# A change to a kernel

A Trainium2 kernel in Tile. Each change is traced through the code before it is run; then its result is given, and at the end why.

## The inputs

From the reference program:

~~~python
kernel_name = 'mk_conv_preact_d4_conv_nchw48_dd09d2'
~~~

The reference program's inputs, by name, type and shape:

~~~text
x: float32 [4, 48, 256, 256]
L0_conv_qkv_w: float32 [144, 48, 1, 1]
L0_conv_dw_w: float32 [144, 1, 3, 3]
L0_conv_proj_w: float32 [48, 48, 1, 1]
L0_conv_temperature: float32 [1, 1, 1]
L1_conv_W1: float32 [48, 16]
L1_conv_b1: float32 [16]
L1_conv_gamma: float32 [8]
L1_conv_beta: float32 [8]
L1_conv_dw_w: float32 [8, 1, 3, 3]
L1_conv_dw_b: float32 [8]
L1_conv_pw_w: float32 [8, 8, 1, 1]
L1_conv_pw_b: float32 [8]
L1_conv_W2: float32 [8, 48]
L1_conv_b2: float32 [48]
L2_conv_down_w: float32 [48, 48, 5]
L2_conv_down_b: float32 [48]
L2_conv_right_w: float32 [48, 48, 5]
L2_conv_right_b: float32 [48]
L2_conv_left_w: float32 [48, 48, 5]
L2_conv_left_b: float32 [48]
L3_conv_down_w: float32 [48, 48, 5]
L3_conv_down_b: float32 [48]
L3_conv_right_w: float32 [48, 48, 5]
L3_conv_right_b: float32 [48]
L3_conv_left_w: float32 [48, 48, 5]
L3_conv_left_b: float32 [48]
~~~

## The kernel

This version passes the check below. Parts that the changes do not touch are left out, as marked.

~~~python
from contextlib import ExitStack
import numpy as np
import concourse.bass as bass
import concourse.tile as tile
from concourse import mybir
from concourse._compat import with_exitstack
F32 = mybir.dt.float32
AF = mybir.ActivationFunctionType
ALU = mybir.AluOpType
AX = mybir.AxisListType
PSUM = bass.MemoryType.PSUM
DRAM = bass.MemoryType.DRAM
B, C, H, W = 4, 48, 256, 256
G = 16
P = 96
# ... lines 16 to 21 stand in the diff
GN_EPS = 1e-5
LN_EPS = 1e-5
def _constants():
    i = np.arange(128)
    p = np.arange(P)
    group = lambda x: (x % C) // 3
    parts = {
        "ident": np.eye(128),
        "mean6": np.pad((group(p)[:, None] == group(p)[None]) / 6.0, ((0, 32), (0, 0))),
        "mean8": (i[:, None] // F == i[None] // F) / float(F),
        "ones": np.ones((128, 128)),
        "half": np.pad((p[:, None] // C == np.arange(2)[None]).astype(float), ((0, 32), (0, 0))),
        "part": np.stack(
            [i < C, (i >= C) & (i < P), i >= P, (i < 16) | (i >= 112), (i >= 16) & (i < 112)], 1
        ).astype(float),
        "sel": np.pad((np.arange(C)[:, None] == np.arange(3 * 128)[None] % C).astype(float), ((0, 80), (0, 0))),
        "avg24": np.concatenate(
            [(group(128 * m + i)[:, None] == group(np.arange(C))[None]) / 24.0 for m in range(3)], 1
        ),
        "of_group": np.pad((p[:, None] == 3 * np.arange(G)[None]).astype(float), ((0, 32), (0, 0))),
    }
    at, n = {}, 0
    for k, v in parts.items():
        at[k] = (n, n + v.shape[1])
        n += v.shape[1]
    return at, np.ascontiguousarray(np.concatenate(list(parts.values()), 1).astype(np.float32))
class Coefs:
    def __init__(self, nc, pool, at, cst):
        self.nc, self.at = nc, at
        self.t = pool.tile([128, cst.shape[1]], F32, tag="cst", name="cst")
        nc.sync.dma_start(self.t, cst)
        self.eps = pool.tile([128, 1], F32, tag="eps", name="eps")
        nc.gpsimd.memset(self.eps, GN_EPS)
    def __getitem__(self, key):
# ... lines 56 to 67 stand in the diff
            pg = psum.tile([P, 1], F32, tag="small", name="pg")
            nc.tensor.matmul(pg, lhsT=self[mean, P], rhs=mv[:, 0:1], start=True, stop=True)
            nc.vector.tensor_copy(m, pg)
            nc.vector.tensor_sub(d, mv[:, 0:1], m)
            nc.vector.tensor_mul(d, d, d)
            nc.vector.tensor_add(d, d, mv[:, 1:2])
        def stds():
            pv = psum.tile([P, 1], F32, tag="small", name="pv")
            nc.tensor.matmul(pv, lhsT=self[mean, P], rhs=d, start=True, stop=True)
            nc.scalar.activation(s, pv, AF.Sqrt, bias=self.eps[:P])
            nc.vector.reciprocal(out[:, 0:1], s)
            nc.vector.scalar_tensor_tensor(out[:, 1:2], m, -1.0, out[:, 0:1], ALU.mult, ALU.mult)
        return [means, stds]
def ahead(items, load, work):
    items = list(items)
    loaded = load(items[0])
    for i, item in enumerate(items):
        now = loaded
        if i + 1 < len(items):
# ... lines 87 to 111 stand in the diff
        for h in range(2):
            p0 = h * HW // 2 + i * n_st
            nc.sync.dma_start(t[h * C : (h + 1) * C], x[b * C : (b + 1) * C, p0 : p0 + n_st])
        def add():
            for c in range(4):
                nc.vector.bn_stats(stat[b][:, i * 4 + c, :], t[:, c * 512 : (c + 1) * 512])
# ... lines 118 to 124 stand in the diff
    nc.sync.dma_start(wqk_sb, wqk)
    wd = wp.tile([P, 3, 3, P], F32, tag="wd", name="wd")
# ... lines 127 to 152 stand in the diff
    wv_sb = wp.tile([C, 2 * 128], F32, tag="wv", name="wv_sb")
    nc.sync.dma_start(wv_sb, wv)
    dwv_sb = wp.tile([C, 9], F32, tag="dwv", name="dwv_sb")
    nc.sync.dma_start(dwv_sb, dwv)
    proj_sb = wp.tile([C, C], F32, tag="proj", name="proj_sb")
# ... lines 158 to 270 stand in the diff
        def keep_tap(tx):
            nc.vector.tensor_copy(pj[:, tx], held["out"])
        def ring_rows():
            out = small([128, 4, P], "prow")
            for s in range(2):
                for q in range(2):
                    for tx in range(3):
                        nc.tensor.matmul(
                            out[:, 2 * s + q, :],
                            lhsT=ends[:, s, 128 * q + tx : 128 * q + tx + 128],
                            rhs=(w0[:, tx, 2], w1[:, tx, 0])[s],
                            start=tx == 0,
                            stop=tx == 2,
                        )
            held["out"] = out
        def ring_cols():
            out = small([128, 4, P], "pcol")
            for s, tx in enumerate((2, 0)):
                at, up = cols[:, s, 1:129], cols[:, s, 0:128]
                for i, todo in enumerate(
                    (((at, wc[:, s, 0]), (up, w1[:, tx, 0])), ((up, wc[:, s, 1]), (at, w0[:, tx, 2])))
                ):
                    for j, (lhsT, rhs) in enumerate(todo):
                        nc.tensor.matmul(out[:, 2 * s + i, :], lhsT=lhsT, rhs=rhs, start=j == 0, stop=j == 1)
            held["out"] = out
        def ring_ends():
            out = small([1, 4, P], "pend")
            for s, tx in enumerate((2, 0)):
                for i, rhs in enumerate((wc[:, s, 1], w1[:, tx, 0])):
                    nc.tensor.matmul(out[:, 2 * s + i, :], lhsT=cols[:, s, 128:129], rhs=rhs, start=True, stop=True)
            held["out"] = out
        ring = []
        def keep_ring(n):
            pos = one.tile([n, 4, P], F32, tag=f"pos{len(ring)}", name="pos")
            neg = one.tile([n, 4, P], F32, tag=f"neg{len(ring)}", name="neg")
            nc.vector.tensor_copy(pos, held["out"])
            nc.vector.tensor_scalar_mul(neg, pos, -1.0)
            ring.append((pos, neg))
        def total():
# ... lines 310 to 316 stand in the diff
            for i, (lhsT, rhs) in enumerate(todo):
                nc.tensor.matmul(out, lhsT=lhsT, rhs=rhs, start=i == 0, stop=i == len(todo) - 1)
            held["out"] = out
        def diagonal():
            g = held["g"] = one.tile([P, P], F32, tag="gs", name="gs")
            nc.vector.tensor_copy(g, held["out"])
            dg = held["dg"] = one.tile([P, P], F32, tag="dg", name="dg")
            nc.vector.tensor_mul(dg, g, k["ident", P][:, :P])
        def norms():
            held["out"] = small([C, P], "pr")
            nc.tensor.matmul(held["out"], lhsT=k["ones", P][:, :C], rhs=held["dg"], start=True, stop=True)
        def soft():
            norm = one.tile([C, P], F32, tag="norm", name="norm")
            nc.vector.tensor_scalar_max(norm, held["out"], 1e-24)
            nc.scalar.activation(norm, norm, AF.Sqrt)
            nc.vector.reciprocal(norm, norm)
            qn = one.tile([C, C], F32, tag="qn", name="qn")
            nc.vector.tensor_mul(qn, norm[:, 0:C], k["ident", C][:, :C])
            rq = one.tile([C, 1], F32, tag="rq", name="rq")
            nc.vector.reduce_sum(rq, qn, axis=AX.X)
            lg = held["lg"] = one.tile([C, C], F32, tag="lg", name="lg")
            nc.vector.tensor_mul(lg, held["g"][:C, C:P], norm[:, C:P])
            nc.vector.tensor_scalar(lg, lg, rq, temp_sb, ALU.mult, ALU.mult)
            mx = one.tile([C, 1], F32, tag="mx", name="mx")
            nc.vector.reduce_max(mx, lg, axis=AX.X)
            nc.vector.tensor_scalar_mul(mx, mx, -1.0)
            nc.scalar.activation(lg, lg, AF.Exp, bias=mx)
            den = one.tile([C, 1], F32, tag="den", name="den")
            nc.vector.reduce_sum(den, lg, axis=AX.X)
            nc.vector.reciprocal(den, den)
            nc.vector.tensor_scalar_mul(lg, lg, den)
        def project():
            held["out"] = small([C, C], "pproj")
            nc.tensor.matmul(held["out"], lhsT=held["lg"], rhs=proj_sb, start=True, stop=True)
        def keep_project():
            pa = held["pa"] = one.tile([C, 9, C], F32, tag="pa", name="pa")
            for t in range(9):
                nc.vector.tensor_scalar_mul(pa[:, t, :], held["out"], dwv_sb[:, t : t + 1])
        def taps(i):
            out = small([128, 3, 3, C], "pw")
# ... lines 357 to 359 left out
        def weights(i):
            py = one.tile([128, 3, 3, C], F32, tag="py", name="py")
            nc.vector.tensor_copy(py, held["out"])
            w = yp.tile([128, 3, 2, C], F32, tag=f"wy{b}_{i}", name=f"wy{b}_{i}")
            part = k["part", 128]
            def put(o, dy, which, more=False):
                at = part[:, which : which + 1]
                if more:
                    nc.vector.scalar_tensor_tensor(w[:, :, o], py[:, dy], at, w[:, :, o], ALU.mult, ALU.add)
                else:
                    nc.vector.tensor_scalar_mul(w[:, :, o], py[:, dy], at)
            if i == 0:
                put(0, 1, 0)
                put(0, 2, 1, True)
                put(0, 0, 2, True)
                put(1, 0, 0)
                put(1, 1, 1, True)
            else:
                put(0, 0, 3)
                put(1, 2, 4)
            wy[b, i] = w
        pieces = []
        for tx in range(3):
            pieces += [lambda tx=tx: by_tap(tx), lambda tx=tx: keep_tap(tx)]
        for make, n in ((ring_rows, 128), (ring_cols, 128), (ring_ends, 1)):
            pieces += [make, lambda n=n: keep_ring(n)]
        pieces += [total, diagonal, norms, soft, project, keep_project]
# ... lines 387 to 398 stand in the diff
        g1.append(yp.tile([128, 2], F32, tag=f"g1_{b}", name="g1"))
        g2.append(yp.tile([128, 2], F32, tag=f"g2_{b}", name="g2"))
        g = coef[b]
        nc.sync.dma_start(g1[b][0:P], g)
        nc.sync.dma_start(g1[b][P:128], g[0:32])
        nc.sync.dma_start(g2[b][0:16], g[32:C])
        nc.sync.dma_start(g2[b][16:112], g)
        nc.sync.dma_start(g2[b][112:128], g[32:C])
    def load(it):
        b, n = it
        t = big.tile([128, 12, W], F32, tag="even", name="t", bufs=2)
        nc.sync.dma_start(t.rearrange("p m w -> p (m w)"), xc[b, n])
        return t[:, :M], t[:, M:]
    def norm(v, t, g, zero):
        nc.gpsimd.memset(v[:, :, 0:1], 0.0)
        nc.gpsimd.memset(v[:, :, W + 1 : W + 2], 0.0)
        nc.scalar.activation(v[:, :, 1 : W + 1], t, AF.Identity, bias=g[:, 1:2], scale=g[:, 0:1])
        for lo, hi, r in zero:
            nc.gpsimd.memset(v[lo:hi, r], 0.0)
    def normed(it, ts):
        b, n = it
        x1n = big.tile([128, M, W + 2], F32, tag="x1n", name="x1n")
        x2n = big.tile([128, 4, W + 2], F32, tag="x2n", name="x2n")
        norm(x1n, ts[0], g1[b], [(P, 128, 0)] if n == 0 else [])
        norm(
            x2n,
            ts[1],
            g2[b],
            [(0, 16, 0)] if n == 0 else [(64, 112, 3)] if n == NB - 1 else [],
        )
        return x1n, x2n
    items = [(b, n) for b in range(B) for n in range(NB)]
    ahead_ = {0: load(items[0])}
    ready = {0: normed(items[0], ahead_[0])}
    stats = {}
    ends = []
    unwritten = []
    def block(u):
        b, n = items[u]
        if n == 0:
            stats[b] = small_p.tile([P, NB * 4, 6], F32, tag="st", name="st")
        held = {}
        def full(c):
            if c == 0:
                if u + 1 < len(items):
                    ahead_[u + 1] = load(items[u + 1])
                while unwritten:
                    unwritten.pop(0)()
                held["ps"] = {}
                held["w"] = [wy[b, i].rearrange("p x r o -> p x (r o)") for i in range(2)]
            ps = (banks if c % 2 else spare).tile([P, 2, W], F32, tag="bank", name="py")
            held["ps"][c] = ps
            x1n = ready[u][0]
            for dx in range(3):
                nc.tensor.matmul(
                    ps, lhsT=held["w"][0][:, dx], rhs=x1n[:, 2 * c : 2 * c + 2, dx : dx + W], start=dx == 0, stop=False
                )
        def rest(q):
            x2n = ready[u][1]
            for dx in range(3):
                for s in range(2):
                    here = slice(64 * s, 64 * s + 64)
                    nc.tensor.matmul(
                        held["ps"][q + 2 * s],
                        lhsT=held["w"][1][here, dx],
                        rhs=x2n[here, 2 * q : 2 * q + 2, dx : dx + W],
# ... lines 465 to 467 left out
            if q == 0:
                held["y"] = big.tile([P, M, W], F32, tag="y", name="y", bufs=2)
# ... lines 470 to 472 left out
            for c in (q, q + 2):
                part = held["y"][:, 2 * c : 2 * c + 2, :]
                nc.vector.tensor_add(part, held["ps"][c], t1[:P, 2 * c : 2 * c + 2, :])
# ... lines 476 to 485 left out
            if n == NB - 1:
                mv = small_p.tile([P, 2], F32, tag="mv", name="mv")
# ... lines 488 to 491 left out
        for piece in block(u):
# ... lines 493 to 498 left out
    todo = [(u, q) for u in range(NB, len(items)) for q in range(2)]
# ... lines 500 to 512 left out
        for piece in tick(t, conv, not todo):
            piece()
def gated_layer(ctx, tc, banks, p_small, x1, x2r, w1, w2, dw, ends, pw, cols, b2, k, coef1, coef2):
    nc = tc.nc
    wp = ctx.enter_context(tc.tile_pool(name="t_w", bufs=1))
    tok = ctx.enter_context(tc.tile_pool(name="t_tok", bufs=1))
    feat = ctx.enter_context(tc.tile_pool(name="t_feat", bufs=2))
    res = ctx.enter_context(tc.tile_pool(name="t_res", bufs=1))
    NJ = H // (2 * R)
    T = W // 4
    CH = 2 * W
    NI = 6
    items = [(b, j) for b in range(B) for j in range(NJ)]
    quarter = [(0, 0), (1, 1), (3, 2), (4, 3), (1, 0), (2, 1), (4, 2), (5, 3)]
    w1_sb = wp.tile([128, 2, 8, 32], F32, tag="w1", name="w1_sb")
# ... lines 528 to 532 left out
    ends_sb = wp.tile([80, 128], F32, tag="ends", name="ends_sb")
# ... lines 534 to 536 left out
    col = wp.tile([128, 6], F32, tag="cols", name="col")
# ... lines 538 to 542 left out
    NN = 4
    n_sb = [wp.tile([128, 2, W + 2], F32, tag=f"n{i}", name=f"n{i}") for i in range(NN)]
    near = [wp.tile([2 * F, 2, W + 2], F32, tag=f"near{i}", name=f"near{i}") for i in range(NN)]
    shifted = [wp.tile([80, 2, W], F32, tag=f"nears{i}", name=f"nears{i}") for i in range(2)]
# ... lines 547 to 556 left out
    for half in range(2):
        ps = p_small.tile([128, 1], F32, tag="small", name="pcsum")
        project(ps, half, lambda t: k["ones", 128][:, 0:1])
        nc.vector.tensor_copy(csum[:, half : half + 1], ps)
    scale, bias = {}, {}
    def strips(b):
        got = []
        for c in range(2):
            spread = feat.tile([P, G], F32, tag="spread", name="spread")
            nc.vector.tensor_scalar_mul(spread, k["of_group", P], coef1[b][:, c : c + 1])
            ps = p_small.tile([128, G], F32, tag="small", name="pstrip")
# ... lines 568 to 571 left out
        scale[b] = got[0]
        bias[b] = feat.tile([128, 2, G], F32, tag="bias", name="bias")
        for half in range(2):
# ... lines 575 to 577 left out
    toks, pairs, xts = {}, {}, {}
    h1s, h2s, ds, sqs, gs, xrs, ys, yrs, stats = {}, {}, {}, {}, {}, {}, {}, {}, {}
    def load(c):
        b, j = items[c]
        t = toks[c] = tok.tile([128, R, 4 * C], F32, tag="tok", name="tok")
        flat = x1[b].rearrange("c n -> (c n)")[j * 2 * R * W * C : (j + 1) * 2 * R * W * C]
        src = flat.rearrange("(k r t n) -> k t r n", k=2, r=R, t=T)
        for kk in range(2):
            nc.sync.dma_start(t[kk * T : (kk + 1) * T], src[kk])
    def relay(c):
        m = pairs[c] = tok.tile([128, 4, R, C], F32, tag="pairs", name="pairs")
# ... lines 589 to 591 left out
    def transposed(c, i):
        m = pairs[c].rearrange("p q r e -> p q (r e)")
        pt = banks.tile([128, 4, 128], F32, tag="bank", name="ptok")
        for q in range(4):
            nc.tensor.transpose(pt[:, q, :], m[:, q, 128 * i : 128 * i + 128], k["ident", 128])
        xt = feat.tile([128, CH], F32, tag="xt", name="xt", bufs=NI)
        xts[c, i] = xt
        if i % 2:
            nc.scalar.copy(xt, pt.rearrange("p q n -> p (q n)"))
        else:
            nc.vector.tensor_copy(xt, pt.rearrange("p q n -> p (q n)"))
    by_token = lambda t: t.rearrange("p (q k t) -> p k q t", q=4, k=2)
    def hidden(c, half):
        b, j = items[c]
        ph = banks.tile([128, CH], F32, tag="bank", name="ph")
        project(ph, half, lambda t: xts[c, t])
        h = feat.tile([128, CH], F32, tag=f"hid{half}", name="h")
        for kk in range(2):
            g = 2 * j + kk
            nc.scalar.activation(
# ... lines 612 to 614 left out
                bias=bias[b][:, half, g : g + 1],
                scale=scale[b][:, g : g + 1],
# ... lines 617 to 623 left out
    def centered(c):
        pm = banks.tile([128, CH], F32, tag="bank", name="pm")
        h2 = h2s.pop(c)
        nc.tensor.matmul(pm, lhsT=k["mean8", 128], rhs=h2, start=True, stop=True)
        d = ds[c] = feat.tile([128, CH], F32, tag="d", name="d")
        nc.vector.tensor_sub(d, h2, pm)
        sq = sqs[c] = feat.tile([128, CH], F32, tag="sq", name="sq", bufs=1)
        nc.gpsimd.tensor_mul(sq, d, d)
    def normed(c):
        b, j = items[c]
        pv = banks.tile([128, CH], F32, tag="bank", name="pvar")
        nc.tensor.matmul(pv, lhsT=k["mean8", 128], rhs=sqs.pop(c), start=True, stop=True)
        v = feat.tile([128, CH], F32, tag="v", name="v", bufs=1)
        nc.scalar.activation(v, pv, AF.Sqrt, bias=eps)
# ... lines 638 to 641 left out
        nc.scalar.activation(
# ... lines 643 to 645 left out
            bias=col[:, 3:4],
            scale=col[:, 2:3],
        )
        here, a, z = near[c % NN], slice(0, F), slice(F, 2 * F)
        top, last = n[0:F], n[128 - F : 128]
# ... lines 651 to 663 left out
    def gate(c):
        n = n_sb[c % NN]
        psp = banks.tile([128, 2, W], F32, tag="bank", name="psp")
# ... lines 667 to 669 left out
        pch = banks.tile([128, 2, W], F32, tag="bank", name="pch")
        nc.tensor.matmul(pch, lhsT=pw_sb, rhs=n[:, :, 1 : W + 1], start=True, stop=True)
        flat = lambda t: t.rearrange("p k w -> p (k w)")
        sp = feat.tile([128, CH], F32, tag="sp", name="sp")
        nc.scalar.activation(sp, flat(psp), AF.Identity, bias=col[:, 4:5])
# ... lines 675 to 677 left out
    def load_x(c, ip):
# ... lines 679 to 682 left out
        src = x1[b].rearrange("c (h w) -> c h w", w=W)[:, 2 * j * R : 2 * (j + 1) * R, :]
        src = src.rearrange("c (q i r) w -> i r c q w", i=2, r=2)
# ... lines 685 to 688 left out
        nc.scalar.activation(t, t, AF.Identity, bias=b2_sb)
    def output(c, ip, alone):
# ... lines 691 to 697 left out
        ps = []
        for q in range(4):
            p = banks.tile([P, 2, W], F32, tag="bank", name="pout")
            here = slice(32 * q, 32 * q + 32)
# ... lines 702 to 724 left out
        def write():
            for r in range(2):
                here = slice(r * C, (r + 1) * C)
# ... lines 728 to 732 left out
    after = []
    unwritten = []
    def finish(c, ip):
        b, j = items[c]
        flat = ys.pop((c, ip)).rearrange("p i a w -> p (i a w)")
        for i in range(4):
            nc.vector.bn_stats(stats[b][:, j * 8 + 4 * ip + i, :], flat[:, i * 512 : (i + 1) * 512])
        if ip and j == NJ - 1:
            mv = feat.tile([P, 2], F32, tag="mv1", name="mv1")
            nc.vector.bn_aggr(mv, stats.pop(b).rearrange("p a b -> p (a b)"))
            after.extend(k.group_norm_pieces(feat, p_small, mv, "mean6", coef2[b]))
    def tick(c, conv, alone):
        n, old = len(items), c - 2
        now, was, new = 0 <= c < n, 0 <= old < n, c + 1 < n
        def first():
# ... lines 748 to 759 left out
        def last():
# ... lines 761 to 806 left out
    got = []
    for pos in range(NPOS):
        lo = pos * C
# ... lines 810 to 815 left out
def scans(ctx, tc, x2r, out, wts, biases, dram, k, coef2, spare):
    nc = tc.nc
    pool = lambda name, bufs, **how: ctx.enter_context(
        tc.tile_pool(name=name, bufs=bufs, reuse_waits="tile", **how)
    )
    RING, SLOT, BIG = 3 * NPOS * 128, 4096, 3 * 4096
    big = [pool("c_big0", 1)]
    wp = pool("c_w", 2)
    work = pool("c_work", 1)
# ... lines 825 to 828 left out
    small = pool("c_ps", 1, space=PSUM)
    psum = pool("c_psum", 1, space=PSUM)
    pieces = pieces_of_lines()
    chunk = lambda m: slice(128 * m, 128 * m + 128)
    NBK = 8
# ... lines 834 to 843 left out
    for layer in range(2):
        b_sb.append(work.tile([128, 3, 3], F32, tag=f"b{layer}", name=f"b{layer}"))
# ... lines 846 to 854 left out
    def step(w, bias, old, new, inp, then=()):
        ps = [spare.tile([128, 512], F32, tag="bank", name="ps")[:, :128] for _ in range(2)]
        ps.append(psum.tile([128, 512], F32, tag="bank", name="ps")[:, :128])
        for n, (m, q) in enumerate(ORDER):
            here, there = slice(0, 128), slice(0, 128)
            if (m, q) == (0, 2):
                here, there = slice(B, 128), slice(0, 128 - B)
            if (m, q) == (2, 0):
                here, there = slice(0, 128 - B), slice(B, 128)
            first = n in (0, 2, 6)
            last = n in (4, 5, 8)
# ... lines 866 to 876 left out
        for piece in then:
            pin(piece())
    def spread(coefs, name):
        ps = small.tile([128, 3, 2 * B], F32, tag="small", name="pspread")
# ... lines 881 to 904 left out
    coefs = spread(coef2[:C].rearrange("p b s -> p (b s)"), "spread0")
    for layer in range(2):
        bias = b_sb[layer]
# ... lines 908 to 911 left out
        Rd = [dram.tile([128, RING], F32, tag=f"R{layer}_{a}", name="R") for a in range(32)]
        flat = lambda t: t.rearrange("p i m n -> p (i m n)")
        KEEP = 5
        def norms(t, x, al):
            got = []
            for m in range(3):
                for b in range(B):
                    def piece(m=m, b=b):
                        g = coefs[:, m, b]
                        dst = t[:, :, m].rearrange("p i (n g b) -> p i n g b", n=NBK, b=B)[:, :, :, :, b]
                        if layer == 0:
                            src = x.rearrange("p (m b i n a g) -> p m b i n a g", m=3, b=B, i=NPOS, n=NBK, a=4)
                            src = src[:, m, b, :, :, al]
                        else:
                            src = x.rearrange("p (m i n b g a) -> p m i n b g a", m=3, i=NPOS, n=NBK, g=4, b=B)
                            src = src[:, m, :, :, b, :, al]
# ... lines 928 to 931 left out
        def copy_rows(x, J):
            def pieces_of(m):
                got = {}
                def one(b):
                    if b == 0:
                        got["t"] = slot_of.take("xr")
                    src = x.rearrange("p (m b i a g) -> p m b i g a", m=3, b=B, a=4, g=4)[:, m, b]
# ... lines 939 to 949 left out
        D = {}
        D[0] = ring_tile("d")
        for piece in norms(D[0][0], xin, 0):
# ... lines 953 to 955 left out
        for a in range(32):
# ... lines 957 to 968 left out
            todo = []
            if a + 1 < 32:
                D[a + 1] = ring_tile("d")
                todo = norms(D[a + 1][0], xin if al < 3 else xnext[0], (al + 1) % 4)
# ... lines 973 to 989 left out
        last = work.tile([128, 3, 128], F32, tag="last", name="last")
# ... lines 991 to 1055 left out
        ready = {}
        R = {}
# ... lines 1058 to 1062 left out
        R[0] = ring_tile("r")
# ... lines 1064 to 1127 left out
        for t_ in reversed(range(32)):
            n, gl = t_ // 4, t_ % 4
            t, h = R.pop(t_)
            for j in reversed(range(NPOS)):
# ... lines 1132 to 1134 left out
                then = [stats.pop(0)] if stats else []
# ... lines 1136 to 1144 left out
                if layer == 1 and wl < NPOS and (wl % 2 == 0 or wc < 2):
                    to = 1 if wc < 2 else 2
                    for m in range(3):
                        here = slice(512 * wl, 512 * (wl + to))
                        nc.sync.dma_start(out[n, chunk(m), here], s[m][:, here])
# ... lines 1150 to 1152 left out
                if layer == 0 and wl % 16 == 0:
                    half = wl // 16
                    for m in range(3):
                        for b in range(B):
                            def stat(m=m, b=b, s=s, at=2 * n + half, half=half):
                                v = s[m].rearrange("p (q b e) -> p q b e", b=B, e=16)[:, :, b]
                                return nc.vector.bn_stats(parts[:, m, b, at, :], v[:, :, 8 * half : 8 * half + 8])
                            stats.append(stat)
                    if half == 0:
                        if n > 0:
                            write_Y(s, n, 0, 512)
                            written.append(n)
                        done.append(hs)
            give(h)
            look_ahead()
            while ring_of.free and min(R, default=t_) > 0:
                new = min(R, default=t_) - 1
                R[new] = ring_tile("r")
                nc.sync.dma_start(flat(R[new][0]), Rd[new])
        for f in stats:
            f()
        if layer == 0:
# ... lines 1175 to 1180 left out
            mv = work.tile([128, 3, B, 2], F32, tag="mv", name="mv")
            for m in range(3):
                for b in range(B):
                    nc.vector.bn_aggr(mv[:, m, b], parts[:, m, b].rearrange("p a b -> p (a b)"))
            mean = work.tile([C, 2 * B], F32, tag="mean", name="mean")
            av = k["avg24", 128].rearrange("p (m c) -> p m c", m=3)
            def average(src, dst, cols):
                ps = small.tile([C, B], F32, tag="small", name="pavg")
                for m in range(3):
                    nc.tensor.matmul(ps, lhsT=av[:, m], rhs=src[:, m], start=m == 0, stop=m == 2)
                return ps
            gc = work.tile([C, B, 2], F32, tag="gc", name="gc")
            nc.vector.tensor_copy(mean[:, :B], average(mv[:, :, :, 0], None, B))
            ps = small.tile([128, 3, B], F32, tag="small", name="pmean")
            for m in range(3):
                nc.tensor.matmul(ps[:, m], lhsT=k["sel", C][:, chunk(m)], rhs=mean[:, :B], start=True, stop=True)
            dev = work.tile([128, 3, B], F32, tag="dev", name="dev")
            nc.vector.tensor_sub(dev, mv[:, :, :, 0], ps)
            nc.vector.tensor_mul(dev, dev, dev)
            nc.vector.tensor_add(dev, dev, mv[:, :, :, 1])
            nc.scalar.activation(mean[:, B:], average(dev, None, B), AF.Sqrt, bias=k.eps[:C])
            nc.vector.reciprocal(gc[:, :, 0], mean[:, B:])
            nc.vector.scalar_tensor_tensor(gc[:, :, 1], mean[:, :B], -1.0, gc[:, :, 0], ALU.mult, ALU.mult)
            coefs = spread(gc.rearrange("p b s -> p (b s)"), "spread1")
@with_exitstack
def program(ctx, tc, a, out, at):
    nc = tc.nc
    const = ctx.enter_context(tc.tile_pool(name="const", bufs=1))
    dram = ctx.enter_context(tc.tile_pool(name="dram", bufs=1, space=DRAM))
    k = Coefs(nc, const, at, a["cst"])
    coefs = [
        [const.tile([P, 2], F32, tag=f"coef{layer}_{b}", name=f"coef{layer}_{b}") for b in range(B)]
        for layer in range(2)
    ]
    coef2 = const.tile([P, B, 2], F32, tag="coef2", name="coef2")
    spare = ctx.enter_context(tc.tile_pool(name="spare", bufs=2, space=PSUM))
    x1 = [dram.tile([C, HW], F32, tag=f"x1_{b}", name=f"x1_{b}") for b in range(B)]
    x2r = [dram.tile([8 * C, 8, 1024], F32, tag=f"x2r_{b}", name=f"x2r_{b}") for b in range(B)]
    def gated(ctx, tc, banks, p_small):
        names = ("w1", "w2", "dw", "ends", "pw", "cols", "b2")
# ... lines 1221 to 1227 stand in the diff
    for i in range(n):
        out[i, :, i, :] = m
    return out.reshape(n * m.shape[0], n * m.shape[1])
def _layout(v):
    v = {name: np.asarray(x) for name, x in v.items()}
    a = {"x": v["x"].reshape(B * C, HW)}
    xp = np.pad(v["x"], ((0, 0), (0, 0), (1, 1), (0, 0)))
    xc = np.zeros((B, NB, 128, 12, W), v["x"].dtype)
    for n in range(NB):
        every = lambda c, h, m: xp[:, c, h + 1 : h + 2 * m : 2]
        h0, t = n * R, xc[:, n]
        t[:, 0:C, 0:8] = every(slice(0, C), h0, 8)
        t[:, C:P, 0:8] = every(slice(0, C), h0 + 1, 8)
        t[:, P:128, 0:8] = every(slice(0, 32), h0 - 1, 8)
        for s, (before, past) in enumerate((((0, 16), (16, 64)), ((112, 128), (64, 112)))):
# ... lines 1243 to 1248 stand in the diff
    a["dwqk"] = dw[: 2 * C].reshape(2 * C, 3, 3).transpose(2, 1, 0).reshape(9, 2 * C)
    c = np.arange(C)
    a["wv"] = qkv[2 * C :][:, np.concatenate([c, c, c[:32], c[32:], c, c, c[32:]])]
    a["dwv"] = dw[2 * C :]
    a["projT"] = v["L0_conv_proj_w"].reshape(C, C).T
    a["temp"] = v["L0_conv_temperature"].reshape(1)
    W1, W2 = v["L1_conv_W1"], v["L1_conv_W2"]
    w1 = np.zeros((6 * 128, 2, 4, 4, F), W1.dtype)
    for r in range(R):
        w1[r * C : (r + 1) * C, :, r // 4, r % 4, :] = W1.reshape(C, 2, F)
    w1 = w1.reshape(6, 128, 2, 4, 32)
    quarter = [(0, 0), (1, 1), (3, 2), (4, 3), (1, 0), (2, 1), (4, 2), (5, 3)]
    a["w1"] = np.stack([w1[t, :, :, q, :] for t, q in quarter], 2)
    w2 = np.zeros((4, 2, 2, F, 2, 2, C), W2.dtype)
    tap = v["L1_conv_dw_w"].reshape(F, 3, 3)
    dw1 = np.zeros((R, F, 3, R, F), tap.dtype)
    near = np.zeros((80, R, F), tap.dtype)
    f = np.arange(F)
# ... lines 1267 to 1269 left out
    for r in range(R):
        for dy in range(3):
            if 0 <= r + dy - 1 < R:
                for dx in range(3):
                    dw1[r + dy - 1, f, dx, r, f] = tap[:, dy, dx]
    for dx in range(3):
        near[32 * dx + f, 0, f] = tap[:, 0, dx]
        near[32 * dx + F + f, R - 1, f] = tap[:, 2, dx]
    a["w2"] = w2.reshape(128, 2, P)
    a["dw"] = dw1.reshape(128, 3, 128)
    a["ends"] = near.reshape(80, 128)
    a["pw"] = _block_diag(v["L1_conv_pw_w"].reshape(F, F).T, G)
    one = np.stack(
# ... lines 1283 to 1292 left out
    a["cols"] = np.concatenate([one] * R, 0)
    a["b2"] = np.concatenate([v["L1_conv_b2"]] * 2).reshape(P, 1)
    f = np.arange(3 * 128)
    line = np.repeat(np.arange(3) * NPOS, 3 * 128) - NPOS + np.tile(f // C, 3)
    for layer in (2, 3):
        ws, bs = [], []
        for way in ("down", "right", "left"):
# ... lines 1300 to 1302 left out
            full = np.where(near, w[(f % C)[None], np.tile(f % C, 3)[:, None], np.clip(t, 0, 4)], 0)
            full = full.reshape(3, 3, 128, 3, 128)
            group = {(0, 2): 0, (2, 0): 2}
            ws.append(np.stack([full[group.get((m, q), 1), q, :, m] for m, q in ORDER], 1).reshape(128, 9 * 128))
            bs.append(np.tile(v[f"L{layer}_conv_{way}_b"], NPOS).reshape(3, 128).T)
        a[f"c{layer}w"] = np.stack(ws, 0).astype(np.float32)
        a[f"c{layer}b"] = np.stack(bs, 1).reshape(128, 9)
    return {name: np.ascontiguousarray(x) for name, x in a.items()}
def _in_order(out):
    out = out.reshape(8, NPOS, C, NPOS, 8, B, 4, 4)
    return np.ascontiguousarray(out.transpose(5, 2, 4, 7, 1, 0, 6, 3)).reshape(B, C, H, W)
def kernel(**inputs):
# ... lines 1315 to 1317 left out
    at, arrays["cst"] = _constants()
# ... lines 1319 to 1328 left out
~~~

## The check

Each version is built for the chip and then run in the instruction-level simulator with its race detector on. The run must end, and the outputs must be finite and agree with the reference within bounds. A version can fail by a data race, a semaphore race, a deadlock, NaN or inf, wrong values, a read of memory that it has not written, or a refusal by the build. The simulator fills memory that was never written with NaN and refuses most reads of bytes that still belong to an earlier tile. Tile gives a tile its slot at its first write; tiles of one tag take their slots in the order in which the code first writes them, while other ready work may be reordered; a deadlock over slots is found when the kernel is built.

## Change 1, to the kernel above

~~~diff
--- before.py
+++ after.py
@@ -16,6 +16,9 @@
 HW = H * W
 R = 16
 NB = H // R
+PH, PW = 16, 32
+HALO = PW + 4
+NPT = 4
 F = 8
 NPOS = 8
 ORDER = [(0, 0), (0, 1), (1, 1), (1, 0), (0, 2), (1, 2), (2, 1), (2, 0), (2, 2)]
@@ -56,12 +59,13 @@
         name, n = key
         lo, hi = self.at[name]
         return self.t[:n, lo:hi]
-    def group_norm(self, work, psum, mv, mean, out):
-        for piece in self.group_norm_pieces(work, psum, mv, mean, out):
+    def group_norm(self, work, psum, mv, mean, out, m):
+        for piece in self.group_norm_pieces(work, psum, mv, mean, out, m):
             piece()
-    def group_norm_pieces(self, work, psum, mv, mean, out, name=""):
+    def group_norm_pieces(self, work, psum, mv, mean, out, m=None, name=""):
         nc = self.nc
-        m = work.tile([P, 1], F32, tag=f"gn_m{name}", name="gn_m")
+        if m is None:
+            m = work.tile([P, 1], F32, tag=f"gn_m{name}", name="gn_m")
         d = work.tile([P, 1], F32, tag=f"gn_d{name}", name="gn_d")
         s = work.tile([P, 1], F32, tag=f"gn_s{name}", name="gn_s")
         def means():
@@ -87,25 +91,23 @@
             loaded = load(items[i + 1])
         work(item, now)
 @with_exitstack
-def layers01(ctx, tc, x, xc, x1, wqk, dwqk, wv, dwv, projT, temp, k, coef, coef1, gated, spare):
+def layers01(ctx, tc, x, xp, xe, inside, xc, x1, wqk, dwqk, wv, dwv, projT, temp, k, coef, coef1, gated, spare):
     nc = tc.nc
     yp = ctx.enter_context(tc.tile_pool(name="a_y", bufs=1))
-    big = ctx.enter_context(tc.tile_pool(name="a_big", bufs=1))
     small_p = ctx.enter_context(tc.tile_pool(name="a_small", bufs=2))
     p_small = ctx.enter_context(tc.tile_pool(name="a_ps", bufs=1, space=PSUM))
     sctx = ExitStack()
     wp = sctx.enter_context(tc.tile_pool(name="a_w", bufs=1))
     sums_p = sctx.enter_context(tc.tile_pool(name="a_sums", bufs=2))
-    tp = sctx.enter_context(tc.tile_pool(name="a_t", bufs=3))
     work = sctx.enter_context(tc.tile_pool(name="a_work", bufs=2))
     one = sctx.enter_context(tc.tile_pool(name="a_one", bufs=1))
     pctx = ExitStack()
-    p_t = pctx.enter_context(tc.tile_pool(name="a_pt", bufs=2, space=PSUM))
+    patch = pctx.enter_context(tc.tile_pool(name="a_patch", bufs=2, side="right"))
     p_acc = pctx.enter_context(tc.tile_pool(name="a_pg", bufs=1, space=PSUM))
     M = R // 2
     half = k["half", P]
-    rows_of = lambda b: x[b * C : (b + 1) * C, :].rearrange("c (h w) -> c h w", w=W)
     n_st = M * W
+    mean = [work.tile([P, 1], F32, tag="mean0", name=f"mean0_{b}", bufs=B) for b in range(B)]
     stat = [work.tile([P, NB * 4, 6], F32, tag="st0", name=f"st0_{b}", bufs=B) for b in range(B)]
     def input_stats(b, i):
         t = sums_p.tile([P, n_st], F32, tag="sx", name="sx")
@@ -118,7 +120,7 @@
             if i == NB - 1:
                 mv = work.tile([P, 2], F32, tag="mv0", name="mv0")
                 nc.vector.bn_aggr(mv, stat[b].rearrange("p a b -> p (a b)"))
-                k.group_norm(work, p_small, mv, "mean6", coef[b])
+                k.group_norm(work, p_small, mv, "mean6", coef[b], mean[b])
         return add
     ahead(range(NB), lambda i: input_stats(0, i), lambda i, add: add())
     wqk_sb = wp.tile([P, P], F32, tag="wqk", name="wqk_sb")
@@ -127,26 +129,18 @@
     nc.gpsimd.dma_start(wd.rearrange("p x y o -> p (x y o)"), dwqk.rearrange("t o -> (t o)").partition_broadcast(P))
     for t in range(9):
         nc.vector.tensor_mul(wd[:, t // 3, t % 3, :], wd[:, t // 3, t % 3, :], wqk_sb)
-    wu = wp.tile([P, 4, 3, P], F32, tag="wu", name="wu")
-    we = wp.tile([P, 3, 3, P], F32, tag="we", name="we")
-    wo = wp.tile([P, 3, 3, P], F32, tag="wo", name="wo")
-    halves = wp.tile([P, 2], F32, tag="halves", name="halves")
-    nc.vector.tensor_scalar_mul(halves, half, 0.5)
+    inside_sb = wp.tile([C, 6 * 128], F32, tag="inside", name="inside_sb")
+    nc.sync.dma_start(inside_sb, inside)
+    wd2 = wp.tile([112, 9 * P], F32, tag="wd2", name="wd2")
+    nc.gpsimd.memset(wd2, 0.0)
+    for lo, at in ((0, 0), (C, 64)):
+        nc.sync.dma_start(wd2[at : at + C], wd[lo : lo + C].rearrange("p x y o -> p (x y o)"))
     w0 = wp.tile([P, 3, 3, P], F32, tag="w0", name="w0")
     w1 = wp.tile([P, 3, 3, P], F32, tag="w1", name="w1")
     wc = wp.tile([P, 2, 2, P], F32, tag="wc", name="wc")
     for i in range(3):
         nc.vector.tensor_scalar_mul(w0[:, i], wd[:, i], half[:, 0:1])
         nc.vector.tensor_scalar_mul(w1[:, i], wd[:, i], half[:, 1:2])
-        nc.vector.tensor_scalar_mul(we[:, i], wd[:, i], halves[:, 0:1])
-    nc.vector.tensor_copy(wu[:, 0], w1[:, 0])
-    nc.vector.tensor_copy(wu[:, 3], w0[:, 2])
-    for i in range(2):
-        nc.vector.tensor_add(wu[:, 1 + i], w0[:, i], w1[:, i + 1])
-    for i in range(3):
-        nc.vector.tensor_scalar_mul(wo[:, i], wd[:, i], halves[:, 1:2])
-        if i:
-            nc.vector.tensor_add(wo[:, i], wo[:, i], w0[:, i - 1])
     for side, tx in enumerate((2, 0)):
         nc.vector.tensor_add(wc[:, side, 0], w0[:, tx, 1], w1[:, tx, 2])
         nc.vector.tensor_add(wc[:, side, 1], w0[:, tx, 0], w1[:, tx, 1])
@@ -158,113 +152,120 @@
     nc.sync.dma_start(proj_sb, projT)
     temp_sb = wp.tile([C, 1], F32, tag="temp", name="temp_sb")
     nc.gpsimd.dma_start(temp_sb, temp.partition_broadcast(C))
-    shifted = [wp.tile([128, R + 2, P], F32, tag=f"xs{i}", name=f"xs{i}") for i in range(3)]
-    for t in shifted:
-        nc.gpsimd.memset(t, 0.0)
     late = []
     def some_late():
         if late:
             late.pop(0)()
     def edges_of(b):
+        raw = work.tile([P, 2, H // 2 + W], F32, tag="edge", name="edge", bufs=1)
+        nc.scalar.dma_start(raw.rearrange("p s n -> p (s n)"), xe[b])
+        flat = raw.rearrange("p s n -> p (s n)")
         cols = work.tile([P, 2, H // 2 + 2], F32, tag="cols", name="cols")
         ends = work.tile([P, 2, W + 2], F32, tag="ends", name="ends")
-        nc.gpsimd.memset(cols, 0.0)
-        nc.gpsimd.memset(ends, 0.0)
+        g = coef[b]
+        for t, lo, n in ((cols, 0, H // 2), (ends, H, W)):
+            nc.gpsimd.memset(t, 0.0)
+            src = flat[:, lo : lo + 2 * n].rearrange("p (s n) -> p s n", s=2)
+            nc.scalar.activation(t[:, :, 1 : n + 1], src, AF.Identity, bias=g[:, 1:2], scale=g[:, 0:1])
         return cols, ends
-    def products(b):
-        acc = [p_acc.tile([P, n], F32, tag=f"acc{i}", name=f"acc{i}") for i, n in enumerate((3 * P, 3 * P, 2 * P))]
-        cols, ends = edges_of(b)
-        before = []
-        def load(n):
-            raw = big.tile([128, 12, W], F32, tag="even", name="raw", bufs=2)[:P, :M]
-            for r in range(2):
-                nc.sync.dma_start(raw[r * C : (r + 1) * C], rows_of(b)[:, n * R + r : n * R + r + R - 1 : 2, :])
-            return raw
-        def transposed(n, raw):
-            g = coef[b]
-            xn = sums_p.tile([P, M, W], F32, tag="xn", name="xn")
-            nc.scalar.activation(xn, raw, AF.Identity, bias=g[:, 1:2], scale=g[:, 0:1])
-            for s in range(2):
-                nc.gpsimd.tensor_copy(cols[:, s, 1 + n * M : 1 + (n + 1) * M], xn[:, :, s * (W - 1)])
-            for s, (nn, m) in enumerate(((0, 0), (NB - 1, M - 1))):
-                if n == nn:
-                    nc.gpsimd.tensor_copy(ends[:, s, 1 : W + 1], xn[:, m, :])
-            xt = tp.tile([128, R + 2, P], F32, tag="xt", name="xt")
-            if before:
-                nc.gpsimd.tensor_copy(xt[:, 0:2, :], before[-1][:, R : R + 2, :])
-            else:
-                nc.gpsimd.memset(xt[:, 0:2, :], 0.0)
-            for q in range(M // 2):
-                pt = p_t.tile([128, 4, 2, C], F32, tag="pt", name="pt")
-                for m in range(2):
-                    for s in range(2):
-                        nc.tensor.transpose(
-                            pt[:, 2 * m : 2 * m + 2, s, :], xn[:, 2 * q + m, s : s + W - 1 : 2], k["ident", P][:, :P]
-                        )
-                nc.vector.tensor_copy(
-                    xt[:, 2 + 4 * q : 6 + 4 * q, :].rearrange("p r o -> p (r o)"), pt.rearrange("p r s c -> p (r s c)")
-                )
-            before.append(xt)
-            xs = shifted[n % 3]
-            flat = lambda t, lo, hi: t[lo:hi].rearrange("p r o -> p (r o)")
-            nc.sync.dma_start(flat(xs, 0, 112), flat(xt, 1, 113))
-            nc.sync.dma_start(flat(xs, 112, 127), flat(xt, 113, 128))
-            return xt, xs
-        def sums(n, ts):
-            xt, xs = ts
-            for h in range(R):
-                first, last = n == 0 and h == 0, n == NB - 1 and h == R - 1
-                here, past = slice(h, h + 3), slice(h, h + 2)
-                nc.tensor.matmul(acc[0], lhsT=xt[:, h + 2, :], rhs=xt[:, here, :], start=first, stop=last)
-                nc.tensor.matmul(acc[1], lhsT=xt[:, h + 2, :], rhs=xs[:, here, :], start=first, stop=last)
-                nc.tensor.matmul(acc[2], lhsT=xs[:, h + 2, :], rhs=xt[:, past, :], start=first, stop=last)
-                some_late()
-        loaded, ready, adding = load(0), None, []
-        for n in range(NB + 1):
-            if n < NB:
-                now, loaded = loaded, load(n + 1) if n + 1 < NB else None
-                new = transposed(n, now)
-            if n < NB and b + 1 < B:
-                adding.append(input_stats(b + 1, n))
-            if n > 0:
-                sums(n - 1, ready)
-                if adding:
-                    adding.pop(0)()
-            ready = new
-        sb = []
-        for i, t in enumerate(acc):
-            c = one.tile([P, t.shape[1] // P, 2, C], F32, tag=f"accs{i}", name=f"accs{i}")
-            v = c.rearrange("p r s c -> p (r s c)")
-            if i == 1:
-                nc.scalar.copy(v, t)
-            else:
-                nc.vector.tensor_copy(v, t)
-            sb.append(c)
-        return sb, cols, ends
+    def means_of(b):
+        dm = work.tile([C, C], F32, tag="dm", name="dm")
+        nc.vector.tensor_scalar(dm, k["ident", C][:, :C], mean[b][:C], -1.0, ALU.mult, ALU.mult)
+        ps = p_small.tile([128, 6, C], F32, tag="small", name="pmask")
+        for i in range(6):
+            nc.tensor.matmul(ps[:, i], lhsT=inside_sb[:, 128 * i : 128 * i + 128], rhs=dm, start=True, stop=True)
+        t = work.tile([128, 6, C], F32, tag="means", name="means")
+        nc.vector.tensor_copy(t, ps)
+        return t
+    def weights_of(b):
+        g = work.tile([112, 1], F32, tag="g2", name="g2")
+        nc.gpsimd.memset(g, 0.0)
+        for lo, at in ((0, 0), (C, 64)):
+            nc.scalar.dma_start(g[at : at + C], coef[b][lo : lo + C, 0:1])
+        t = one.tile([112, 3, 3, P], F32, tag="wdg", name="wdg", bufs=2)
+        nc.gpsimd.tensor_scalar_mul(t.rearrange("p x y o -> p (x y o)"), wd2, g)
+        return t
+    N2 = PH // 2
+    rows_of = lambda t, n: t.rearrange("p (r e) -> p r e", r=n)
+    def load_rows(b, q):
+        t = patch.tile([128, 4, HALO * C], F32, tag="raw", name="raw")
+        lo = 0 if q == 0 else 2
+        nc.sync.dma_start(t[:, lo:], rows_of(xp[b], PH + 2)[:, 2 * q + lo : 2 * q + 4])
+        return t
+    def centered(b, q, raw, last, means):
+        lo = 0 if q == 0 else 2
+        v = 3 if q == N2 - 1 else 0
+        if q:
+            nc.scalar.copy(raw[:, 0:2], last[:, 2:4])
+        wide = raw[:, lo:].rearrange("p r (w c) -> p r w c", c=C)
+        for i, w0, w1 in ((0, 2, PW + 2), (1, 0, 2), (2, PW + 2, HALO)):
+            here = wide[:, :, w0:w1]
+            mean = means[:, v + i : v + i + 1].unsqueeze(1).to_broadcast([128, 4 - lo, w1 - w0, C])
+            nc.vector.tensor_add(here, here, mean)
+    def points(raw, half):
+        lo = half * PW // 2
+        d = [raw[:, i, lo * C : (lo + PW // 2 + 4) * C] for i in range(4)]
+        r = [raw[:, i, (lo + 2) * C : (lo + 2 + PW // 2) * C] for i in range(2)]
+        bt = patch.tile([128, NPT, (PW // 2 + 4) * C], F32, tag="moving", name="moving")
+        at = patch.tile([128, 2, PW // 2 * C], F32, tag="still", name="still")
+        nc.vector.tensor_sub(bt[:, 0], d[0], d[2])
+        nc.vector.tensor_add(bt[:, 1], d[1], d[2])
+        nc.vector.tensor_add(at[:, 0], r[0], r[1])
+        nc.vector.tensor_sub(bt[:, 2], d[2], d[1])
+        nc.vector.tensor_sub(at[:, 1], r[0], r[1])
+        nc.vector.tensor_sub(bt[:, 3], d[1], d[3])
+        return [r[0], at[:, 0], at[:, 1], r[1]], bt
+    def sums(acc, u, ab):
+        still, moving = ab
+        for j in range(0, PW // 2, 2):
+            for i in range(NPT):
+                for s in range(2):
+                    w = j + s
+                    nc.tensor.matmul(
+                        acc[i][64 * s : 64 * s + C],
+                        lhsT=still[i][:, w * C : (w + 1) * C],
+                        rhs=moving[:, i, w * C : (w + 5) * C],
+                        start=u == 0 and j == 0,
+                        stop=u == NU - 1 and j == PW // 2 - 2,
+                    )
+            some_late()
+    def lags_of(acc):
+        kept = []
+        for i in range(NPT):
+            t = one.tile([112, 5 * C], F32, tag=f"acc_sb{i}", name=f"acc_sb{i}")
+            for at in (0, 64):
+                here = slice(at, at + C)
+                by = (1.0, 0.5, 0.5, 1.0)[i]
+                if i % 2:
+                    nc.scalar.mul(t[here], acc[i][here], by)
+                else:
+                    nc.vector.tensor_scalar_mul(t[here], acc[i][here], by)
+            kept.append(t)
+        lags = [one.tile([112, 5, C], F32, tag=f"lag{d}", name=f"lag{d}") for d in range(3)]
+        for t in lags:
+            nc.gpsimd.memset(t, 0.0)
+        for at in (0, 64):
+            here = slice(at, at + C)
+            m = [t[here] for t in kept]
+            out = [t[here].rearrange("p x c -> p (x c)") for t in lags]
+            nc.gpsimd.tensor_sub(out[1], m[1], m[2])
+            nc.gpsimd.tensor_add(m[1], m[1], m[2])
+            nc.gpsimd.tensor_add(out[0], m[0], m[1])
+            nc.gpsimd.tensor_sub(out[2], m[1], m[3])
+            nc.gpsimd.tensor_scalar_mul(lags[0][here, 2], lags[0][here, 2], 0.5)
+        return lags
     wy = {}
-    def attention(b, sb, cols, ends):
-        s1, s2, s3 = sb
+    def attention(b, lags, wdg, cols, ends):
         small = lambda shape, name: p_small.tile(shape, F32, tag="small", name=name)
         pj = one.tile([C, 3, 3, P], F32, tag="pj", name="pj")
         held = {}
-        def by_tap(tx):
-            X = tx - 1
+        def by_tap(to):
             out = small([C, 3, P], "ptap")
             todo = []
             for d in range(3):
-                r, n = 2 - d, 3 - d
-                if d == 0:
-                    todo += [(s1[:, r, 0], we[:, tx], n), (s1[:, r, 1], wo[:, tx], n)]
-                else:
-                    todo += [(s1[:, r, 0], wu[:, X + 2, d:], n), (s1[:, r, 1], wu[:, X + 1, d:], n)]
-                if X >= 0:
-                    todo.append((s2[:, r, 0], wu[:, X, d:], n))
-                if X == 1:
-                    todo.append((s2[:, r, 1], wu[:, 0, d:], n))
-                if d and X == -1:
-                    todo.append((s3[:, r, 0], wu[:, 3, d:], n))
-                if d and X <= 0:
-                    todo.append((s3[:, r, 1], wu[:, X + 3, d:], n))
+                for tx in range(3):
+                    if d or to >= tx:
+                        todo.append((lags[d][:, to - tx + 2, :], wdg[:, tx, d:, :], 3 - d))
             for i, (lhsT, rhs, n) in enumerate(todo):
                 nc.tensor.matmul(out[:, :n, :], lhsT=lhsT, rhs=rhs, start=i == 0, stop=i == len(todo) - 1)
             held["out"] = out
@@ -310,7 +311,7 @@
             out = small([P, P], "pgram")
             todo = []
             for t in range(9):
-                a, w = pj[:, t // 3, t % 3, :], wd[:C, t // 3, t % 3, :]
+                a, w = pj[:, t // 3, t % 3, :], wdg[:C, t // 3, t % 3, :]
                 todo += [(a, w), (w, a)]
             for pos, neg in ring:
                 todo += [(neg[:, i, :], pos[:, i, :]) for i in range(4)]
@@ -387,12 +388,43 @@
         for i in range(2):
             pieces += [lambda i=i: taps(i), lambda i=i: weights(i)]
         return pieces
-    for b in range(B):
-        got = products(b)
-        while late:
-            some_late()
-        late.extend(attention(b, *got))
+    NU = 2 * N2
+    fed = NU - 2
+    adding, raws, of_batch = [], {(0, 0): load_rows(0, 0)}, {}
+    todo, acc, ready = None, None, None
+    for g in range(B * NU + 1):
+        b, u = divmod(g, NU)
+        if g < B * NU:
+            q, part = divmod(u, 2)
+            if u == 0:
+                of_batch[b] = (means_of(b), weights_of(b), *edges_of(b))
+            if part == 0:
+                now = (b, q)
+                then = (b, q + 1) if q + 1 < N2 else (b + 1, 0)
+                if then[0] < B:
+                    raws[then] = load_rows(*then)
+                centered(b, q, raws[now], raws.get((b, q - 1)), of_batch[b][0])
+                raws.pop((b, q - 1), None)
+            new = points(raws[b, q], part)
+            if b + 1 < B and u < fed:
+                for n in range(u * NB // fed, (u + 1) * NB // fed):
+                    while len(adding) > 1:
+                        adding.pop(0)()
+                    adding.append(input_stats(b + 1, n))
+        if g > 0:
+            b, u = divmod(g - 1, NU)
+            if u == 0:
+                acc = [p_acc.tile([128, 512], F32, tag=f"acc{i}", name=f"acc{i}")[:, : 5 * C] for i in range(NPT)]
+            sums(acc, u, ready)
+            while adding and (len(adding) > 1 or u >= fed - 1):
+                adding.pop(0)()
+            if u == NU - 1:
+                while late:
+                    some_late()
+                late.extend(attention(b, lags_of(acc), *of_batch.pop(b)[1:]))
+        ready = new
     pctx.close()
+    big = ctx.enter_context(tc.tile_pool(name="a_big", bufs=1, side="right", reuse_waits="tile"))
     banks = ctx.enter_context(tc.tile_pool(name="a_banks", bufs=5, space=PSUM))
     g1, g2 = [], []
     for b in range(B):
@@ -1221,7 +1253,7 @@
         to = [coef2[:, b] for b in range(B)]
         return gated_layer(ctx, tc, banks, p_small, x1, x2r, *(a[n] for n in names), k, coefs[1], to)
     names = ("wqk", "dwqk", "wv", "dwv", "projT", "temp")
-    layers01(tc, a["x"], a["xc"], x1, *(a[n] for n in names), k, coefs[0], coefs[1], gated, spare)
+    layers01(tc, a["x"], a["xp"], a["xe"], a["inside"], a["xc"], x1, *(a[n] for n in names), k, coefs[0], coefs[1], gated, spare)
     scans(tc, x2r, out, (a["c2w"], a["c3w"]), (a["c2b"], a["c3b"]), dram, k, coef2, spare)
 def _block_diag(m, n):
     out = np.zeros((n, m.shape[0], n, m.shape[1]), m.dtype)
@@ -1243,6 +1275,17 @@
             t[:, before[0] : before[1], 8:] = every(slice(32, C), h0 + 8 * s - 1, 4)
             t[:, past[0] : past[1], 8:] = every(slice(0, C), h0 + 8 * s + 2, 4)
     a["xc"] = xc.reshape(B, NB, 128, 12 * W)
+    wide = np.pad(v["x"], ((0, 0), (0, 0), (2, 0), (2, 2)))[:, :, ::-1]
+    h = (H // PH - 1 - np.arange(H // PH))[:, None] * PH + np.arange(PH + 2)
+    w = np.arange(W // PW)[:, None] * PW + np.arange(HALO)
+    a["xp"] = wide[:, :, h[:, None, :, None], w[None, :, None, :]].transpose(0, 2, 3, 4, 5, 1).reshape(B, 128, -1)
+    pairs = v["x"].reshape(B, C, H // 2, 2, W)
+    side = pairs[..., [0, W - 1]].transpose(0, 3, 1, 4, 2).reshape(B, P, -1)
+    end = pairs[:, :, [0, -1]].transpose(0, 3, 1, 2, 4).reshape(B, P, -1)
+    a["xe"] = np.concatenate([side, end], 2)
+    i = np.arange(128)
+    kinds = [v & s for v in (i >= 0, i >= W // PW) for s in (i >= 0, i % 8 > 0, i % 8 < 7)]
+    a["inside"] = np.tile(np.concatenate(kinds).astype(v["x"].dtype), (C, 1))
     qkv = v["L0_conv_qkv_w"].reshape(3 * C, C)
     dw = v["L0_conv_dw_w"].reshape(3 * C, 9)
     a["wqk"] = np.tile(qkv[: 2 * C].T, (2, 1))
~~~

### Trace

**1. The hunks.**
- Constants: `PH, PW = 16, 32`, `HALO = 36`, `NPT = 4`.
- `group_norm` takes the mean tile `m`; `mean0` has `bufs=B`.
- Pools `a_t`, `a_pt` go. SBUF `a_patch` (bufs 2, right side) enters `pctx`; `a_big` opens after `pctx.close()`.
- New `inside_sb` [48,768] and `wd2` [112,864]; `wu/we/wo` go.
- `edges_of` loads `xe`. New `means_of`, `weights_of`, `load_rows`, `centered`, `points`, `sums`, `lags_of`; four PSUM `acc` tiles.
- `by_tap` and `total` use `lags`, `wdg`.
- New driver loop over `g`; host arrays `xp`, `xe`, `inside`.

**2. Space.** PSUM: `spare` 2, `a_ps` 1, `acc0..3` 4, so 7 of 8 banks. `pmask` is 6·48·4 = 1152 bytes, inside one bank.

SBUF bytes per partition:
- `raw`: 4·1728·4 = 27648, ×2 = 55296. `moving`: 4·960·4 = 15360, ×2 = 30720. `still`: 6144 ×2 = 12288. Patch total 98304.
- `sx`: 8192×2 = 16384. `cst` has 128+96+128+128+2+5+384+144+16 = 1031 columns, 4124 bytes.
- `wd, wd2, w0, w1`: 13824. `wc`, `wqk`, `inside`, `wv`, small weights: about 6300.
- `work`: `st0` 6144, `edge` 3072, `cols` 2080, `ends` 4128, `means` 2304, `dm` 384: about 18200.
- `one`: `wdg` 6912, `acc_sb` 3840, `lag` 2880, `pj` 3456, ring 9216, `pa`/`py` 3456, rest about 1600: 31400.
- `wy`: 9216; `st`: 3072.

About 202000 bytes against roughly 208 KiB = 212992, so 10 KiB remain. Later `a_big` has the same tags as before and `a_patch` is closed.

**3. Operands.** `tensor_scalar(dm, ident, mean[b][:C], -1.0)` starts both inputs at partition 0. GpSimd in `lags_of` touches only SBUF tiles, both inputs at `at`. Partitions 48 and 64 are bridged by DMA only; engine slices start at 0 or 64. Matmul outputs `acc[i][64*s : 64*s+C]` start at column tile 0 or 64, 240 columns wide. The `centered` operands have three free dims, the broadcast on stride 0. `w0, w1` in `centered` are local names and leave the weight tiles alone.

**4. PSUM flags.** `start=u == 0 and j == 0` fires for s=0 and s=1 in one bank. Does the second clear the first? The Trainium skill, PSUM — Partial Sum Buffer, says the clear covers the bank only on the quadrants written. s=0 writes quadrants 0–1, s=1 quadrants 2–3, so the groups are independent. Both use the full 128-row tile. In `by_tap` the first matmul is d=0, tx=0, n=3, covering all 288 columns.

**5. Unwritten bytes.** `raw[:, 0:2]` for q>0 comes from `scalar.copy(raw[:, 0:2], last[:, 2:4])`. `acc_sb` and `acc` are read only on `here`. `lags`, `wd2`, `g2` get a memset first, so rows 48–63 are zeros in both `by_tap` operands. `cols` and `ends` are memset, then filled at `1:n+1`.

**6. The `raw` ring, two slots.** Before the loop (0,0) takes slot A. At g=0, `load_rows(0,1)` takes slot B. At g=2 (q=1), `raws[then] = load_rows(0,2)` needs a slot, which must be A. Readers of (0,0) after its in-place centring at g=0: `points` at g=0 and g=1, `sums` at g=1 and g=2 (`r[0]`, `r[1]` are views of raw), and the copy in `centered(0,1)`. That copy is traced after the load of (0,2), but it needs only (0,0) centred and tile (0,1), which already holds B. It runs on ScalarE, the load on the sync queue. No cycle: the release of A depends on nothing that needs (0,2). The other sync DMA, `sx`, is freed by `bn_stats` traced later on VectorE; at most two `sx` are pending (`while len(adding) > 1`), matching two slots. At q=7 the load of (b+1,0) likewise waits for (b,6).

**7. Other rings.** `points` of g is traced before `sums` of g−1: two live `moving`/`still` tiles, two slots. At g=16, `of_batch[1]` is built while batch 0's `wdg`, `cols`, `ends` live: slot two. At g=32 batch 2 needs batch 0's slot; attention(0) has 20 pieces and `sums` pops 8 per call, so it is finished by g=19. `pmask` is copied out at once, and at u=0 `late` is empty, so no `held["out"]` holds the single `small` slot. The four `acc` tiles are evacuated in `lags_of`, traced before the next allocation at g=17.

**8. Stats timing.** `fed = 14`; n runs over `u*16//14`: u=6 gives 6..7, u=13 gives 14..15. After g=13, `sums` has u=12 and one entry stays; at g=14, u=13 ≥ `fed-1` flushes n=15, which writes `mean[b+1]` and `coef[b+1]` before g=16 reads them.

**9. Layout.** Padded rows 0,1 are zero and x row r is padded row r+2; the flip puts x row r at index 255−r, zeros at 256, 257. Patch k starts at (15−k)·16, so only k=0 has zero rows, local 16 and 17. Partition is 8k+column patch, so those are i<8, matching `i >= W // PW`. At q=7 the rows handled are `lo=2`, local 16,17, with `v=3`. Column masks: left halo off where i%8=0, right where i%8=7. `dm` holds −mean, so padding stays zero. The 1/std enters by `wdg` on both sides of the Gram; `cols`/`ends` are normalised and use unscaled `w0/w1`.

**10. Winograd sums.** m0=r0(d0−d2), m1=½(r0+r1)(d1+d2), m2=½(r0−r1)(d2−d1), m3=r1(d1−d3).
- m1−m2 = r0d1 + r1d2: lag 1.
- m1+m2 = r0d2 + r1d1.
- plus m0: r0d0 + r1d1, lag 0.
- minus m3: r0d2 + r1d3, lag 2.

`out[1]` is traced before `m[1]` is overwritten. So `lags[d][c, e, c'] = Σ X[c,h,w]·X[c',h−d,w+e−2]`. Column indexing: still at halo column lo+2+w, moving at lo+w..lo+w+4; the last slice (15+5)·48 = 960 fits.

**11. Shift signs.** `pj[c', to, k] = Σ_c lags[d][c,e,c']·wdg[c,tx,d+k]`, then paired with `wdg[c', to, k]`. Channel c has row tap d+k, c' has tap k: c' lies d rows above, as in step 10. Column of c' minus c is to−tx = e−2, matching `to - tx + 2`. For d=0 only `to >= tx` is kept and the centre is halved; `(a, w), (w, a)` adds the transpose. The 112-row contraction adds the s=0 and s=1 partial sums, since `wqk` is tiled twice and `coef` repeats on 48–95.

**12. Edges.** `side` is ordered (parity, c | s, row pair), 256 wide; `end` is (parity, c | s, w), 512 wide. Slices `0:256` and `H:H+512` match, and the contents equal the old `xn[:, :, s*(W-1)]` and `xn[:, m, :]`. The ring corrections subtract the same out-of-image terms from the same unrestricted Gram.

**13. Weighing.** No fault was found: indices, masks, flags and algebra close. The riskiest access is the late copy from `last[:, 2:4]` in the two-slot `raw` ring, closed by the copy depending only on tiles that already hold slots. Residual risk lies in builder checks on the right-side pools, the two `start` groups in one bank, and the 10 KiB margin. The version should pass.

Verdict before the run: it passes the check (chance of passing: 66 in 100).

### Result

The version passed the check. It also gave the right result on a Trainium2 chip.

## Why change 1 passed

A near version failed with a data race:

~~~text
PsumBankConflict: PSUM bank conflict (core 0): PE WRITE(ptap_1737) and the earlier PE WRITE(ptap_1737) both use PSUM bank 2, partitions 0-31, and nothing orders them: the earlier instruction is PE instruction #1054 and engine PE is only synchronized with PE instructions through #1040. PSUM collision: two Tensor Engine matmuls from different row tiles (stationary operands at SBUF partitions 0 and 64, tiling mode 64x64) write the same PSUM bank quadrant (partitions 0-47 and 0-47) without ordering. The PE array runs different row tiles of one tiling mode concurrently; on trn2 this is NRT error 1004 (PSUM_COLLISION) at 4 or more fp32 columns per matmul and silently wrong sums at 1-2 columns.
[cut]
~~~

From that version to this one:

~~~diff
--- before.py
+++ after.py
@@ -180,10 +180,9 @@
     def weights_of(b):
         g = work.tile([112, 1], F32, tag="g2", name="g2")
+        nc.gpsimd.memset(g, 0.0)
         for lo, at in ((0, 0), (C, 64)):
             nc.scalar.dma_start(g[at : at + C], coef[b][lo : lo + C, 0:1])
         t = one.tile([112, 3, 3, P], F32, tag="wdg", name="wdg", bufs=2)
-        for at in (0, 64):
-            here = slice(at, at + C)
-            nc.gpsimd.tensor_scalar_mul(t[here].rearrange("p x y o -> p (x y o)"), wd2[here], g[here])
+        nc.gpsimd.tensor_scalar_mul(t.rearrange("p x y o -> p (x y o)"), wd2, g)
         return t
     N2 = PH // 2
@@ -244,4 +243,6 @@
             kept.append(t)
         lags = [one.tile([112, 5, C], F32, tag=f"lag{d}", name=f"lag{d}") for d in range(3)]
+        for t in lags:
+            nc.gpsimd.memset(t, 0.0)
         for at in (0, 64):
             here = slice(at, at + C)
@@ -265,7 +266,5 @@
                 for tx in range(3):
                     if d or to >= tx:
-                        for lo in (0, 64):
-                            here = slice(lo, lo + C)
-                            todo.append((lags[d][here, to - tx + 2, :], wdg[here, tx, d:, :], 3 - d))
+                        todo.append((lags[d][:, to - tx + 2, :], wdg[:, tx, d:, :], 3 - d))
             for i, (lhsT, rhs, n) in enumerate(todo):
                 nc.tensor.matmul(out[:, :n, :], lhsT=lhsT, rhs=rhs, start=i == 0, stop=i == len(todo) - 1)
~~~

The weak place was `by_tap`. `sums` leaves two partial results, on partitions 0–47 and 64–111, and both must be added into one `ptap` tile. The near version looped `for lo in (0, 64)` over `lags[d][here, ...]` and `wdg[here, ...]`. That gave 48-row matmuls with stationary operands at partitions 0 and 64, all writing `out[:, :n, :]` on partitions 0–47 of one bank. The message names this: two writes of `ptap_1737` from different row tiles into bank 2, unordered.

The rule is in the message and in the Trainium skill, PSUM — Partial Sum Buffer, which agree: different row tiles of one tiling mode must not write one bank quadrant at once. These matmuls write 96 to 288 columns, so error 1004 is likely on a chip (not run).

The passing line is `todo.append((lags[d][:, to - tx + 2, :], wdg[:, tx, d:, :], 3 - d))`: one 112-row matmul from partition 0 per term, so no second row tile exists and the contraction adds the halves. It now reads rows 48–63. `nc.gpsimd.memset(t, 0.0)` on `lags`, `nc.gpsimd.memset(g, 0.0)` and the whole-tile `tensor_scalar_mul` with the zeroed `wd2` make those rows zero in both operands.

`sums` is safe because its halves `acc[i][64 * s : 64 * s + C]` are column tiles on different quadrants.

The trace in hindsight. Steps 4, 5 and 11 carried the forecast: separate quadrants in `sums`, zeroed rows 48–63, and the 112-row contraction. The trace never asked about row tiles writing `ptap`, and step 13 ranked the `raw` ring as riskiest instead.

Step 7 is false in "attention(0) has 20 pieces": there are 6+6+6+4 = 22. At 8 per call, g=17 to 19 pop up to 24, so "finished by g=19" stands.

Step 2's space after `a_patch` closes rested on left-out lines. Step 12's claim on the ring corrections was asserted, not worked through.

The build and the runs settle the right-side pools, the space margin and the two `start` groups in one bank.

To carry over. When partial sums on partitions 0 and 64 are to be added in one PSUM tile, check whether the matmuls come from different row tiles. If one matmul spans both halves instead, check that the gap rows are written in both operands, with zeros in at least one and finite values in the other.
